# A change to a kernel

A Trainium2 kernel in raw Bass. Each change is traced through the code before it is run; then its result is given, and at the end why.

## The inputs

From the reference program:

~~~python
kernel_name = 'mk_gnn_resnorm_d2_gnn_r8_24be26'
~~~

The reference program's inputs, by name, type and shape:

~~~text
x: float32 [12500, 64]
src: int32 [212500]
dst: int32 [212500]
edge_attr_16: float32 [212500, 16]
L0_gnn_W1: float32 [144, 64]
L0_gnn_b1: float32 [64]
L0_gnn_W2: float32 [144, 64]
L0_gnn_b2: float32 [64]
L0_gnn_W3: float32 [144, 64]
L0_gnn_b3: float32 [64]
L1_gnn_W_edge: float32 [2, 64, 16]
L1_gnn_b_edge: float32 [2, 64]
L1_gnn_W_pre: float32 [2, 64, 192]
L1_gnn_b_pre: float32 [2, 64]
L1_gnn_W_post: float32 [2, 64, 1024]
L1_gnn_b_post: float32 [2, 64]
L1_gnn_W_lin: float32 [2, 64, 64]
L1_gnn_b_lin: float32 [2, 64]
L1_gnn_bn_gamma: float32 [2, 64]
L1_gnn_bn_beta: float32 [2, 64]
~~~

## The kernel

This version passes the check below. Parts that the changes do not touch are left out, as marked.

~~~python
from contextlib import ExitStack
import numpy as np
import concourse.bass as bass
from concourse import mybir
F32 = mybir.dt.float32
I32 = mybir.dt.int32
I16 = mybir.dt.int16
BF16 = mybir.dt.bfloat16
F16 = mybir.dt.float16
ALU = mybir.AluOpType
ACT = mybir.ActivationFunctionType
AX_X = mybir.AxisListType.X
N, E, D, FE = 12500, 212500, 64, 16
P = 128
G = 8
GE = G * P
SLOTS = 4
# ... lines 18 to 38 left out
POS_P = [p for p in range(TURN) if KINDS[p] == "P"]
# ... lines 40 to 78 left out
        def sem(name):
            sems.append(nc.alloc_semaphore(name + tag))
            return sems[-1]
# ... lines 82 to 99 left out
        We, be, Wp, bp, Wo, bo, Wl, bl, bn_g, bn_b = (t[layer] for t in weights)
# ... lines 101 to 129 left out
        for to, of in self.loads:
# ... lines 131 to 191 left out
        sb, ps, sem = chip.scope(ctx)
# ... lines 193 to 509 left out
        before = load_entry(chip, eng, 1, entry, 0, NG * NP // P)
# ... lines 511 to 516 left out
        before = read(row + 1, 0, NGC * most)
# ... lines 518 to 563 left out
def conv_pass(chip, layer, table, src_cols, ea_cols, W, bias, out_rows, counted, degree_rows=None, x_rows=None, var_rows=None):
# ... lines 565 to 584 left out
    with ExitStack() as ctx:
        sb, ps, sem = chip.scope(ctx)
# ... lines 587 to 642 left out
        s_row = [sem(f"s_row{p}") for p in range(len(POS_P))]
# ... lines 644 to 811 left out
        def _(pool):
# ... lines 813 to 823 left out
            with pool.Fori(0, KT) as k:
                for p, pos in enumerate(POS_P):
# ... lines 826 to 828 left out
                    for j in range(GC):
# ... lines 830 to 832 left out
                        ).then_inc(s_row[p], 16)
        @block.tensor
        def _(pe):
# ... lines 836 to 907 left out
            def by_window(k, pos, slot):
                n = nth[pos]
                if slot is not None:
                    pe.wait_ge(s_row[slot], k * (16 * GC) + 16 * GC)
# ... lines 912 to 1061 left out
        def _(act):
# ... lines 1063 to 1164 left out
            with act.Fori(0, KT) as k:
                for pos in range(TURN):
                    if pos in POS_P:
# ... lines 1168 to 1170 left out
                        act.wait_ge(s_row[p], k * (16 * GC) + 16 * GC)
# ... lines 1172 to 1544 left out
        self.x, self.to = x, to
# ... lines 1546 to 1593 left out
        sb, ps, sem = chip.scope(ctx)
# ... lines 1595 to 1630 left out
        def _(pool):
            rest = shared[:2] + shared[3:]
            for tile, rows in rest:
                pool.dma_start(tile, rows).then_inc(s_shared, 16)
            pool.wait_ge(s_shared, 16 * len(rest))
        @block.tensor
        def _(pe):
            def turn(c):
                i = c % DEEP
                pe.wait_ge(s_norm, c // CHUNKS + 1)
                if c >= DEEP:
                    pe.wait_ge(s_xt, c - DEEP + 1)
                for h in range(2):
                    two = b[:, c * B + 2 * h:c * B + 2 * h + 2, :].rearrange("p b f -> p (b f)")
                    t = pe.transpose(p_x[:, i, h * P:(h + 1) * P], two, chip.ident[:, :])
                t.then_inc(s_turn, 1)
            def multiply(c):
                i = c % DEEP
                pe.wait_ge(s_xt, c + 1)
                if c >= DEEP:
                    pe.wait_ge(s_stage, c - DEEP + 1)
                for h in range(2):
                    t = pe.matmul(p_q[:, i, h * P:(h + 1) * P], x_t[:, i, h * P:(h + 1) * P], w.source[:, :],
                                  start=True, stop=True)
                t.then_inc(s_q, 1)
            for c in range(NCH + 1):
                if c < NCH:
                    turn(c)
                if c == 0:
                    pe.wait_ge(s_source, 16)
                if c:
                    multiply(c - 1)
        @block.scalar
        def _(act):
            act.wait_ge(s_eps, 1)
            act.wait_ge(s_var, 16)
            nc.scalar.activation(var[:, 1, :], var[:, 0, :], ACT.Sqrt, bias=eps[:, 0:1], scale=1.0 / D).then_inc(s_sd, 1)
            for c in range(NCH):
                act.wait_ge(s_turn, c + 1)
                if c >= DEEP:
                    act.wait_ge(s_q, c - DEEP + 1)
                nc.scalar.copy(x_t[:, c % DEEP, :], p_x[:, c % DEEP, 0:PAIR]).then_inc(s_xt, 1)
        @block.vector
        def _(v):
            v.memset(eps[:, :], EPS_LN).then_inc(s_eps, 1)
            v.wait_ge(s_sd, 1)
            v.reciprocal(var[:, 2, :], var[:, 1, :]).then_inc(s_rsd, 1)
            v.wait_ge(s_rsd, 1)
            def scale(n):
                v.wait_ge(s_b[n], 16)
                by = var[:, 2, piece(n)].unsqueeze(2).broadcast_to([P, W, D])
                v.tensor_tensor(b[:, piece(n), :], b[:, piece(n), :], by, ALU.mult).then_inc(s_norm, 1)
            scale(0)
            for c in range(NCH):
                if c % CHUNKS == 0 and c // CHUNKS + 1 < PIECES:
                    scale(c // CHUNKS + 1)
                v.wait_ge(s_q, c + 1)
                v.tensor_copy(q[:, c * B:(c + 1) * B, :], p_q[:, c % DEEP, 0:B * D].rearrange("p (b f) -> p b f", b=B))\
                 .then_inc(s_stage, 1)
def pna_pass(chip, w, q_rows, src_cols, ea_blocks, flags, x_rows, node_rows):
    nc = chip.nc
    acc = chip.acc2
    with ExitStack() as ctx:
        sb, ps, sem = chip.scope(ctx)
        idx = sb("idx", [P, SLOTS, G], I32)
        data = sb("data", [P, SLOTS, G, D])
        feat = sb("feat", [G * FE, SLOTS, P])
        t3 = sb("t3", [P, SLOTS, G, 3, D])
        reset = sb("reset", [P, SLOTS, GE], BF16)
        run = sb("run", [P, 2, GE])
        back = sb("back", [P, G, P])
        hot = sb("hot", [P, 2, 2, G, P])
        scratch = sb("scratch", [1, 8])
        near = sb("near", [P, 2 * G])
        p_feat = ps("p_feat", [P, 2, CH])
        p_turn = ps("p_turn", [P, GE])
        p_back = ps("p_back", [P, GE])
        part = ps("part", [P, 2, 2, P])
        chip.p_ramp = ps("p_ramp", [P, P])
        s_idx = [sem(f"s_idx{r}") for r in range(SLOTS)]
        s_edge = [sem(f"s_edge{r}") for r in range(SLOTS // 2)]
        s_reset = [sem(f"s_reset{r}") for r in range(SLOTS // 2)]
        s_row = [sem(f"s_row{r}") for r in range(SLOTS)]
        s_ready = sem("s_ready")
        s_feat = sem("s_feat")
        s_t = sem("s_t")
        s_split = sem("s_split")
        s_turn = sem("s_turn")
        s_run = sem("s_run")
        s_back = sem("s_back")
        s_bcopy = sem("s_bcopy")
        s_hot = sem("s_hot")
        s_near = sem("s_near")
        s_ramp = sem("s_ramp")
        s_part = sem("s_part")
        s_added = sem("s_added")
        s_hot_x = sem("s_hot_x")
        s_part_x = sem("s_part_x")
        s_added_x = sem("s_added_x")
        cnt_row, rden_row, has_row, att_row, amp_row = (node_rows[n] for n in range(5))
        low, high = slice(0, D), slice(D, P)
        x_in = sb("x_in", [P, B, D])
        x_t = sb("x_t", [D + 1, CH])
        rden = sb("rden", [P, CH])
        own = sb("own", [P, CH])
        scales = sb("scales", [P, CH])
        moments = sb("moments", [P, CH])
        eps = sb("eps", [P, 1])
        p_x, p_own, p_wide, p_att = p_turn[low, 0:CH], p_turn[:, CH:], p_feat[:, 0, :], p_back[low, 0:CH]
        s_ones = sem("s_ones")
        s_loads = sem("s_loads")
        s_x_turned = sem("s_x_turned")
        s_x_t = sem("s_x_t")
        s_x_beside = sem("s_x_beside")
        s_moments = sem("s_moments")
        s_squares = sem("s_squares")
        s_var = sem("s_var")
        s_sd = sem("s_sd")
        s_own = sem("s_own")
        s_own_scaled = sem("s_own_scaled")
        s_post = sem("s_post")
        s_z = sem("s_z")
        s_nodes = sem("s_nodes")
        block = ctx.enter_context(nc.Block())
        last_k = NG // SLOTS - 1
        LOADS = 6 * 16
        def nodes(eng, k, body, ready=None):
            finished_quads(eng, quads_of(eng, chip.nodes, k - 1), body, ready)
        at_nodes = lambda n, width: bass.ds(n * CH, width)
        def turns(eng, body):
            with eng.Fori(0, last_k) as k:
                for r in range(SLOTS):
                    body(k, r, True)
            for r in range(SLOTS):
                body(last_k, r, r < SLOTS - 1)
        @block.sync
        def _(sp):
            def load(k, two, fresh):
                r, g = 2 * two, k * SLOTS + 2 * two
                if not fresh:
                    sp.wait_ge(s_feat, g - (SLOTS - 2))
                    gate(sp)
                sp.dma_start(feat[:, r:r + 2, :], ea_blocks[bass.ds(g * P, 2 * P), :].rearrange("(c p) f -> p c f", p=P))\
                  .then_inc(s_edge[two], 16)
                if not fresh:
                    sp.wait_ge(s_run, g - (SLOTS - 3))
                    gate(sp)
                sp.dma_start(reset[:, r:r + 2, :].rearrange("p c e -> p (c e)"),
                             flags[bass.ds(g * GE, 2 * GE)].rearrange("(a e) -> a e", a=1).broadcast_to([P, 2 * GE]))\
                  .then_inc(s_reset[two], 16)
            def load_nodes(n):
                sp.wait_ge(s_nodes, n + 1)
                gate(sp)
                sp.wait_ge(s_loads, n * LOADS + 16)
                gate(sp)
                sp.dma_start(x_in[:, :, :], rows_of(x_rows, n)).then_inc(s_loads, 16)
                sp.dma_start(rden[:, :], spread(rden_row, n, P)).then_inc(s_loads, 16)
                sp.dma_start(own[low, :], spread(has_row, n, D)).then_inc(s_loads, 16)
                sp.dma_start(own[high, :], spread(cnt_row, n, D)).then_inc(s_loads, 16)
                sp.dma_start(scales[low, :], spread(att_row, n, D)).then_inc(s_loads, 16)
                sp.dma_start(scales[high, :], spread(amp_row, n, D)).then_inc(s_loads, 16)
            for two in range(SLOTS // 2):
                load(0, two, True)
            with sp.Fori(1, TURNS) as k:
                for two in range(SLOTS // 2):
                    load(k, two, False)
                nodes(sp, k, load_nodes)
            nodes(sp, TURNS, load_nodes)
            load_nodes(QUADS - 1)
        @block.gpsimd
        def _(pool):
            with pool.Fori(0, TURNS) as k:
                for r in range(SLOTS):
                    pool.wait_ge(s_idx[r], k + 1)
                    pool.wait_ge(s_t, k * SLOTS + (r + 1))
# ... lines 1806 to 1812 stand in the diff
                            in_offset=bass.IndirectOffsetOnAxis(ap=idx[:, r, j:j + 1], axis=0),
                        ).then_inc(s_row[r], 16)
        @block.tensor
        def _(pe):
            def front(k, r):
                g = k * SLOTS + r
                pe.wait_ge(s_edge[r // 2], k * 16 + 16)
                pe.wait_ge(s_t, g + SLOTS - 1)
                gate(pe)
                pe.matmul(p_feat[:, r % 2, :], feat[:, r, :], w.edge[:, :, :].rearrange("p j f -> p (j f)"),
                          start=True, stop=True).then_inc(s_feat, 1)
            def turn_back(e, par):
                pe.wait_ge(s_run, e + 1)
                pe.wait_ge(s_bcopy, e + 1)
                gate(pe)
                for j in range(G):
                    b = pe.transpose(p_back[:, j * P:(j + 1) * P], run[:, par, j * P:(j + 1) * P],
                                     chip.ident[:, :])
                b.then_inc(s_back, 1)
            def sums(x, slot, par):
                for j in range(G):
                    pe.matmul(part[:, x, 0, :], t3[:, slot, j, 1:3, :].rearrange("p b f -> p (b f)"),
                              hot[:, par, 0, j, :], start=(j == 0), stop=(j == G - 1))
            def maxima(x, par):
                for j in range(G):
                    m = pe.matmul(part[:, x, 1, :], back[:, j, :], hot[:, par, 1, j, :],
                                  start=(j == 0), stop=(j == G - 1))
                return m
            def sum_stage(e, slot, turn=None):
                par = slot % 2
                turn_back(e, par)
                pe.wait_ge(s_hot, e + 1)
                pe.wait_ge(s_added, e + 1)
                gate(pe)
                sums(0, slot, par)
                if turn:
                    turn()
                pe.wait_ge(s_bcopy, e + 2)
                gate(pe)
                maxima(0, par).then_inc(s_part, 1)
                def more(n, x):
                    pe.wait_ge(s_hot_x, x)
                    gate(pe)
                    sums(1, slot, par)
                    maxima(1, par).then_inc(s_part_x, 1)
                    pe.wait_ge(s_added_x, x + 1)
                    gate(pe)
                further_windows(chip, pe, e, more)
            def body(k, r, has_next):
                i = k * SLOTS + r
                if has_next:
                    front(k + (r + 1) // SLOTS, (r + 1) % SLOTS)
                def turn():
                    pe.wait_ge(s_split, i + 1)
                    gate(pe)
                    for j in range(G):
                        m = pe.transpose(p_turn[:, j * P:(j + 1) * P],
                                         t3[:, r, j, 0:2, :].rearrange("p b f -> p (b f)"), chip.ident[:, :])
                    m.then_inc(s_turn, 1)
                sum_stage(i, (r + SLOTS - 1) % SLOTS, turn)
            def of_nodes(n, width=CH):
                pe.wait_ge(s_loads, n * LOADS + (LOADS + 16))
                gate(pe)
                for b in range(width // P):
                    t = pe.transpose(p_x[:, b * P:(b + 1) * P], x_in[:, b, :], chip.ident[:, :])
                t.then_inc(s_x_turned, 1)
                def post(m, of, start=False, stop=False):
                    pe.matmul(p_wide[:, 0:width], w.post[:, m, 0:P], of, start=start, stop=stop)
                    return pe.matmul(p_att[:, 0:width], w.post[:, m, P:], of, start=start, stop=stop)
                pe.wait_ge(s_moments, n + 1)
                gate(pe)
                post(1, acc[:, 1, at_nodes(n, width)], start=True)
                pe.wait_ge(s_x_t, n + 1)
                gate(pe)
                pe.matmul(p_own[:, 0:width], w.node[:, :], x_t[:, 0:width], start=True, stop=True).then_inc(s_own, 1)
                pe.wait_ge(s_x_beside, n + 1)
                gate(pe)
                post(2, acc[:, 0, at_nodes(n, width)])
                pe.wait_ge(s_sd, n + 1)
                gate(pe)
                post(0, moments[:, 0:width])
                pe.wait_ge(s_own_scaled, n + 1)
                gate(pe)
                post(3, own[:, 0:width], stop=True).then_inc(s_post, 1)
                pe.wait_ge(s_nodes, n + 2)
                gate(pe)
            def scanned(k):
                pe.wait_ge(s_run, k * SLOTS + 2)
                gate(pe)
            def turn_of_four(k, r, has_next):
                body(k, r, has_next)
                if r == 0:
                    nodes(pe, k, of_nodes, lambda: scanned(k))
            pe.wait_ge(s_ready, 1)
            front(0, 0)
            turns(pe, turn_of_four)
            sum_stage(NG, SLOTS - 1)
            pe.wait_ge(s_ones, 2)
            nodes(pe, TURNS, of_nodes)
            of_nodes(QUADS - 1, END * P)
        @block.scalar
        def _(act):
            def split(g, r):
                act.wait_ge(s_t, g + 1 + SLOTS)
                t = t3[:, r, :, 1, :]
                nc.scalar.mul(t3[:, r, :, 0, :], t, -1.0)
                nc.scalar.activation(t3[:, r, :, 2, :], t, ACT.Square).then_inc(s_split, 1)
            def indices(g, r):
                nc.scalar.copy(idx[:, r, :], chip.src[:, g * G:(g + 1) * G] if isinstance(g, int)
                               else chip.src[:, bass.ds(g * G, G)]).then_inc(s_idx[r], 1)
            def copy_back(e):
                act.wait_ge(s_back, e + 1)
                nc.scalar.copy(back[:, :, :].rearrange("p j f -> p (j f)"), p_back[:, :]).then_inc(s_bcopy, 1)
            def body(k, r, has_next):
                i = k * SLOTS + r
                copy_back(i)
                if has_next:
                    split(i + 1, (r + 1) % SLOTS)
                    indices(i + SLOTS + 1, (r + 1) % SLOTS)
                if r == 0:
                    nodes(act, k, of_nodes)
            def of_nodes(n, width=CH):
                act.wait_ge(s_x_turned, n + 1)
                nc.scalar.copy(x_t[low, 0:width], p_x[:, 0:width]).then_inc(s_x_t, 1)
                act.wait_ge(s_moments, n + 1)
                gate(act)
                nc.scalar.activation(rden[high, 0:width], moments[low, 0:width], ACT.Square).then_inc(s_squares, 1)
                nc.scalar.copy(acc[high, 0, at_nodes(n, width)], p_x[:, 0:width]).then_inc(s_x_beside, 1)
                act.wait_ge(s_var, n * 2 + 2)
                nc.scalar.activation(moments[high, 0:width], moments[high, 0:width], ACT.Sqrt, bias=eps[high, 0:1]).then_inc(s_sd, 1)
            for r in range(SLOTS):
                indices(r, r)
            nc.scalar.copy(chip.p_ramp[:, :], chip.ramp[:, :]).then_inc(s_ramp, 1)
            split(0, 0)
            indices(SLOTS, 0)
            act.wait_ge(s_ones, 2)
            turns(act, body)
            copy_back(NG)
            nodes(act, TURNS, of_nodes)
            of_nodes(QUADS - 1, END * P)
        @block.vector
        def _(v):
            def make_t(k, r):
                g = k * SLOTS + r
                v.wait_ge(s_row[r], k * 16 * G + 16 * G)
                v.wait_ge(s_feat, g + 1)
                v.tensor_tensor(t3[:, r, :, 1, :], data[:, r, :, :],
                                p_feat[:, r % 2, :].rearrange("p (j f) -> p j f", j=G), ALU.add).then_inc(s_t, 1)
            def add(base, n, x):
                at = v.snap((base + n * P).with_bounds(min_val=0, max_val=NP - P))
                return v.tensor_tensor(acc[:, :, bass.ds(at, P)], acc[:, :, bass.ds(at, P)], part[:, x], ALU.add)
            def finish(e, par):
                base = load_entry(chip, v, 2, e, 0, N)
                v.wait_ge(s_part, e + 1)
                v.wait_ge(s_added, e + 1)
                add(base, 0, 0).then_inc(s_added, 1)
                def more(n, x):
                    v.wait_ge(s_added, e + 2)
                    gate(v)
                    v.tensor_copy(near[:, :].unsqueeze(1), chip.ends[:, bass.ds(e, 1), :]).then_inc(s_near, 1)
                    v.wait_ge(s_near, x)
                    build_beyond(chip, v, hot[:, par], near, n).then_inc(s_hot_x, 1)
                    v.wait_ge(s_part_x, x)
                    add(base, n, 1).then_inc(s_added_x, 1)
                    v.wait_ge(s_added_x, x + 1)
                further_windows(chip, v, e, more)
            def body(k, r, has_next):
                i = k * SLOTS + r
                if has_next:
                    make_t(k + (r + 1) // SLOTS, (r + 1) % SLOTS)
                build_hot(chip, v, hot[:, r % 2], i + 1).then_inc(s_hot, 1)
                v.wait_ge(s_turn, i + 1)
                v.wait_ge(s_reset[r // 2], k * 16 + 16)
                v.wait_ge(s_run, i + 1)
                v.tensor_tensor_scan(run[:, r % 2, :], reset[:, r, :], p_turn[:, :],
                                     run[:, (r + 1) % 2, GE - 1:GE], ALU.add, ALU.max).then_inc(s_run, 1)
                finish(i, (r + 1) % 2)
                if r == 0:
                    nodes(v, k, of_nodes, lambda: added(k))
            def added(k):
                v.wait_ge(s_added, k * SLOTS + 2)
                gate(v)
            def of_nodes(n, width=CH):
                v.wait_ge(s_loads, n * LOADS + (LOADS + 16))
                gate(v)
                v.tensor_tensor(moments[:, 0:width], acc[:, 0, at_nodes(n, width)], rden[:, 0:width], ALU.mult).then_inc(s_moments, 1)
                v.wait_ge(s_squares, n + 1)
                v.scalar_tensor_tensor(out=moments[high, 0:width], in0=rden[high, 0:width], scalar=-1.0, in1=moments[high, 0:width],
                                       op0=ALU.mult, op1=ALU.add).then_inc(s_var, 1)
                v.wait_ge(s_var, n * 2 + 1)
                v.tensor_scalar(moments[high, 0:width], moments[high, 0:width], 0.0, None, ALU.max).then_inc(s_var, 1)
                v.wait_ge(s_own, n + 1)
                v.tensor_tensor(own[:, 0:width], own[:, 0:width], p_own[:, 0:width], ALU.mult).then_inc(s_own_scaled, 1)
                v.wait_ge(s_post, n + 1)
                v.tensor_tensor(moments[low, 0:width], scales[high, 0:width], p_wide[high, 0:width], ALU.mult)
                v.tensor_tensor(own[low, 0:width], scales[low, 0:width], p_att[:, 0:width], ALU.mult).then_inc(s_z, 1)
                v.wait_ge(s_z, n * 2 + 1)
                v.tensor_tensor(moments[low, 0:width], moments[low, 0:width], own[low, 0:width], ALU.add).then_inc(s_z, 1)
                v.wait_ge(s_z, n * 2 + 2)
                gate(v)
                v.scalar_tensor_tensor(out=acc[low, 0, at_nodes(n, width)], in0=p_wide[low, 0:width], scalar=w.post_bias[:, 0:1],
                                       in1=moments[low, 0:width], op0=ALU.add, op1=ALU.add).then_inc(s_nodes, 1)
                if width < CH:
                    return
                v.wait_ge(s_nodes, n + 2)
                gate(v)
                v.bn_stats(chip.stats[:, bass.ds(n, 1), :].rearrange("p a s -> p (a s)"), acc[low, 0, at_nodes(n, width)])
            v.memset(x_t[D:, :], 1.0).then_inc(s_ones, 1)
            v.memset(eps[:, :], EPS_STD).then_inc(s_ones, 1)
            for n, (s, count) in enumerate(((s_t, SLOTS), (s_bcopy, 1), (s_added_x, 1), (s_nodes, 1), (s_loads, 16))):
                v.memset(scratch[:, n:n + 1], 0.0).then_inc(s, count)
            v.memset(t3[:, SLOTS - 1], 0.0)
            v.memset(hot[:, 1], 0.0).then_inc(s_hot, 1)
            v.memset(scratch[:, 7:8], 0.0).then_inc(s_ready, 1)
            v.memset(run[:, 1, :], 0.0).then_inc(s_run, 1)
            v.memset(acc[:, :, :], 0.0).then_inc(s_added, 1)
            make_t(0, 0)
            v.wait_ge(s_ramp, 1)
            turns(v, body)
            finish(NG, 1)
            nodes(v, TURNS, of_nodes, lambda: added(TURNS))
            added(TURNS)
            of_nodes(QUADS - 1, END * P)
class BatchSteps:
    def __init__(self, sb, sem, chip, w):
        self.chip, self.w = chip, w
        self.c = sb("c", [D, 6])
        self.by = sb("by", [D, 1])
# ... lines 2041 to 2087 left out
        sb, ps, sem = chip.scope(ctx)
# ... lines 2089 to 2150 left out
        sb, ps, sem = chip.scope(ctx)
# ... lines 2152 to 2249 left out
        sb, ps, sem = chip.scope(ctx)
# ... lines 2251 to 2277 left out
        sb, ps, sem = chip.scope(ctx)
# ... lines 2279 to 2339 left out
~~~

## The check

Each version is built for the chip and then run in the instruction-level simulator with its race detector on. The run must end, and the outputs must be finite and agree with the reference within bounds. A version can fail by a data race, a semaphore race, a deadlock, NaN or inf, wrong values, a read of memory that it has not written, or a refusal by the build. The simulator fills memory that was never written with NaN and refuses most reads of bytes that still belong to an earlier tile. The race detector takes semaphore waits and drains, with what follows from them, as order. Queue order serves between TensorE's matmuls and transposes, except in the row-tile case below; on another engine it does not order a compute instruction's write after an earlier compute instruction's read, whatever the distance. It also counts as data races, when nothing orders them, two engines on one PSUM bank and 32-partition quadrant, reads included; two matmuls from different row tiles of one tiling mode into one bank and quadrant; and two Pool instructions in which different Q7 cores both read or both write the same 16 partitions, the cores being counted from each operand's start partition. A wait on an engine's compute instruction covers its earlier compute instructions. Most reads of SBUF or PSUM bytes last written under another tensor's name are refused, padding included.

## Change 1, to the kernel above

~~~diff
--- before.py
+++ after.py
@@ -1806,7 +1806,7 @@
                     gate(pool)
                     for j in range(G):
                         if j == G // 2:
-                            pool.wait_ge(s_row[r], k * (16 * G) + 16 * j)
+                            pool.wait_ge(s_row[r], k * (16 * G) + 16 * (j // 2))
                             gate(pool)
                         pool.indirect_dma_start(
                             out=data[:, r, j, :], out_offset=None, in_=q_rows[:, :],
~~~

### Trace

1. The diff has one hunk, in `pna_pass`, inside the Pool loop that issues the row gathers. At `j == G // 2` the threshold of the wait on `s_row[r]` changes from `k * (16 * G) + 16 * j` to `k * (16 * G) + 16 * (j // 2)`. It touches semaphore `s_row[r]` for r = 0..3. The buffers `data` and `idx`, the shapes, the increments and the gathers stay as they were.

2. Numbers at the changed line: G = 8, so `G // 2` is 4 and the branch is taken once per slot, at j = 4. The old threshold was k*128 + 64. The new one is k*128 + 16*(4 // 2) = k*128 + 32. It is an integer multiple of 16, so the operand is legal.

3. Who increments `s_row[r]`? In the printed code only the gathers do: `.then_inc(s_row[r], 16)`, eight per (k, r), or 128 per trip. The start-up memset list increments `s_t`, `s_bcopy`, `s_added_x`, `s_nodes` and `s_loads`, but not `s_row`. The base of k*128 therefore matches.

4. First trip, k = 0, r = 0. Pool passes `pool.wait_ge(s_idx[r], k + 1)` and `pool.wait_ge(s_t, k * SLOTS + (r + 1))`, then issues gathers j = 0, 1, 2, 3. Together they bring 64. At j = 4 the old wait asked for 64, which is everything issued so far, so only one set of increments met it. The new wait asks for 32 while four gathers may be in flight. Gathers 0 and 1 can meet it, and so can 1 and 3, or 2 and 3, or partial counts from all four.

5. Does anything order the four completions? Nothing stands between gathers 0 to 3 except issue order on the Pool queue. The Trainium skill's page on DMA bandwidth and descriptors says that nothing orders DMAs across the 16 engines, that the parts of a DMA finish independently, and that when DMAs in flight share a semaphore a threshold below the total can be filled by a later one's early completions. Same-queue issue therefore does not make 32 stand for gathers 0 and 1. The value 32 can be reached by different increments.

6. Middle trip, say k = 10, r = 2. Is the base settled? Pool first waits `s_t` >= 43. The initial memset gives `s_t` 4, and each `make_t` adds 1, so 43 means 39 calls of `make_t`, for g = 0..38. Group g = 38 is k = 9, r = 2, and that `make_t` waited `s_row[2]` >= 9*128 + 128 = 1280. So the previous trip's eight gathers are complete when trip 10 starts at 1280. The new wait asks for 1312 with up to 1344 issued. The ambiguity is again inside the current four gathers and recurs on every trip.

7. Last trip: `pool.Fori(0, TURNS)` ends at k = TURNS - 1, with the same shape and the same threshold of base + 32. The value of TURNS is in lines left out, but no trip differs in form.

8. Could the smaller threshold hang? It is below what the four preceding gathers bring, so it is always reached. No deadlock arises, and at most six gathers of one slot are left outstanding by this wait where the old one let four stand.

9. Does the early pass expose data? Gathers 4 to 7 write `data[:, r, 4..7, :]`, disjoint from `data[:, r, 0..3, :]`, and read other columns of `idx`. The reader, `make_t`, waits `v.wait_ge(s_row[r], k * 16 * G + 16 * G)`, the full total of eight gathers, before reading `data`. The rewrite of `idx[:, r, :]` by ScalarE follows `act.wait_ge(s_t, g + 1 + SLOTS)` in `split`, which follows a `make_t` that saw all eight. For r = 0 and the first refill, `split(0, 0)` waits `s_t` >= 5, so `make_t(0, 0)` is done. Data order is closed by the full wait, and values stay right.

10. Does that harmless data flow excuse the wait? The check counts a wait that different increments can meet as a failure on its own terms, whatever the memory order. `make_t`'s full wait does not change which increments met the earlier one. The other printed waits on `s_row` ask for the full number issued.

11. Weighing: the shapes, space, data and liveness are untouched, so the forecast is neither B, D, F nor H. The fault met first should be at k = 0, r = 0, j = 4: a threshold of 32 against four unordered increments of 16. The structure is present on every schedule, and the forecast is a semaphore race. The remaining doubt is whether the detector treats gathers from one Pool queue as ordered.

Verdict before the run: it fails with a semaphore race (chance of passing: 7 in 100).

### Result

The version failed with a semaphore race.

~~~text
SemaphoreRace: Pool (I-19953) waits for semaphore $108 s_row0_14 >= 32, which can be met by Pool (I-19938) (incremented it to 16), Pool (I-19941) (incremented it to 32) and also by Pool (I-19944) (incremented it to 48), Pool (I-19947) (incremented it to 64): on hardware the wait may pass after either.
~~~

## Trying a fix

Step 4 found this: `s_row0_14 >= 32` is its k = 0, r = 0, j = 4 wait, and I-19938, I-19941, I-19944 and I-19947 are gathers 0 to 3. Gathers 0 and 1 need a semaphore of their own, which `make_t` will await too.

~~~diff
--- before.py
+++ after.py
@@ -1712,4 +1712,5 @@
         s_reset = [sem(f"s_reset{r}") for r in range(SLOTS // 2)]
         s_row = [sem(f"s_row{r}") for r in range(SLOTS)]
+        s_head = [sem(f"s_head{r}") for r in range(SLOTS)]
         s_ready = sem("s_ready")
         s_feat = sem("s_feat")
@@ -1807,10 +1808,10 @@
                     for j in range(G):
                         if j == G // 2:
-                            pool.wait_ge(s_row[r], k * (16 * G) + 16 * (j // 2))
+                            pool.wait_ge(s_head[r], k * (4 * G) + 16 * (j // 2))
                             gate(pool)
                         pool.indirect_dma_start(
                             out=data[:, r, j, :], out_offset=None, in_=q_rows[:, :],
                             in_offset=bass.IndirectOffsetOnAxis(ap=idx[:, r, j:j + 1], axis=0),
-                        ).then_inc(s_row[r], 16)
+                        ).then_inc(s_head[r] if j < G // 4 else s_row[r], 16)
         @block.tensor
         def _(pe):
@@ -1955,5 +1956,6 @@
             def make_t(k, r):
                 g = k * SLOTS + r
-                v.wait_ge(s_row[r], k * 16 * G + 16 * G)
+                v.wait_ge(s_head[r], k * (4 * G) + 4 * G)
+                v.wait_ge(s_row[r], k * (12 * G) + 12 * G)
                 v.wait_ge(s_feat, g + 1)
                 v.tensor_tensor(t3[:, r, :, 1, :], data[:, r, :, :],
~~~

Per trip, `s_head[r]` gains 32 from gathers 0 and 1, and `s_row[r]` gains 96 from gathers 2 to 7. Every wait on either asks for the full number issued, and `make_t` still sees all eight before reading `data`. The Pool wait keeps six gathers allowed outstanding. New risks are four more semaphores, extra register expressions for the new bases, and a left-out reader of `s_row`. None looks likely to bind, so a pass is expected. Chance of passing: 92 in 100.

The patched version passed the check.

The pass confirms that the three hunks together leave no semaphore race and no fault in the outputs; none was tested alone, and the patched version was not run on a chip. The patch cures the fault and keeps the looser limit. It gives up a pass on just any two landed gathers: 0 and 1 must both finish. The doubts about registers, semaphores and a left-out reader of `s_row` did not bind. The printed code shows no other place to mend.

## Why change 1 failed

The rule that decides the case: a wait on a semaphore shared by DMAs in flight must not be one that different increments can meet. Its ground is the Trainium skill's page on DMA bandwidth and descriptors, cited in step 5. Before the change, the threshold was everything issued so far, so one set of increments met it.

For data, only the checker objects: `make_t`'s full wait protected `data` and `idx`, and still does in the failing version.

The trace in hindsight. The forecast was right, for the right cause, and steps 4 and 5 decided it. Step 8 is false in "at most six gathers of one slot are left outstanding": as step 4 itself allows partial counts from all four, 32 can be eight increments from each, so eight gathers can be unfinished once j = 4..7 are issued. Six holds for whole steps of 16, and it holds in the patched version, whose wait covers gathers 0 and 1 in full. The result settles the doubt in step 11: the detector does not take the increments of these gathers on one Pool queue as ordered. Step 7 left TURNS unseen, and nothing rested on it.

To carry over. When a threshold on a semaphore shared by several DMAs in flight is lowered, compare it with the total issued by then; a partial threshold that different increments can meet is a semaphore race, even if a later full wait protects the data, and a semaphore of its own whose full count is awaited cures it, as here.
